# Schedule of the weight checks on the Scalar engine during the first feed-forward layer of a fused cross-attention and FFN kernel in raw Bass

A Trainium2 kernel in raw Bass, reviewed for correctness before it was run.

## The reference

~~~python
import numpy as np
import jax
import jax.numpy as jnp
def _softmax(x, axis=-1):
    return jax.nn.softmax(x, axis=axis)
def _gelu(x):
    return jax.nn.gelu(x, approximate=True)
def _silu(x):
    return jax.nn.silu(x)
def _sigmoid(x):
    return jax.nn.sigmoid(x)
def _layernorm(x, axis=-1, eps=1e-05):
    m = jnp.mean(x, axis=axis, keepdims=True)
    v = jnp.var(x, axis=axis, keepdims=True)
    return (x - m) / jnp.sqrt(v + eps)
def _scatter_add(tgt, idx, src, axis=0):
    return tgt.at[idx].add(src)
def _segment_sum(src, seg, n):
    return jax.ops.segment_sum(src, seg, n)
kernel_name = 'mk_xattn_ffn_d1_seqx_r4_f8169c'
def setup_inputs(seed: int=0):
    np.random.seed(seed)
    _w = jnp.asarray
    def _rec_inputs():
        import jax
        import jax.numpy as jnp
        _rk = jax.random.key(seed)
        x = -0.000125 + 0.9999 * jax.random.normal(jax.random.fold_in(_rk, 1), (8, 256, 256), jnp.float32)
        _lenS = 256 - jax.random.randint(jax.random.fold_in(_rk, 7), (8,), 0, max(1, 256 // 4) + 1, jnp.int32)
        _lenS2 = 120 - jax.random.randint(jax.random.fold_in(_rk, 8), (8,), 0, max(1, 120 // 4) + 1, jnp.int32)
        _ctx_1024P = jax.random.normal(jax.random.fold_in(_rk, 11), (8, 16, 256), jnp.float32)
        _ctx_1024c = jax.random.dirichlet(jax.random.fold_in(_rk, 511), 0.3 * jnp.ones((16,), jnp.float32), (8, 120))
        _ctx_1024t = jnp.einsum('bsk,bkd->bsd', _ctx_1024c, _ctx_1024P)
        _ctx_1024t = _ctx_1024t * jax.lax.rsqrt(jnp.mean(jnp.square(_ctx_1024t)) + 1e-12) * 0.953939
        ctx_1024 = -1.78809e-06 + 0.0312453 * (_ctx_1024t + 0.3 * jax.random.normal(jax.random.fold_in(_rk, 611), (8, 120, 256), jnp.float32))
        return (x, ctx_1024)
    x, ctx_1024 = _rec_inputs()
    def _L0_xattn_setup():
        import jax, jax.numpy as jnp
        import numpy as np
        E, T, H, F = (16, 512, 256, 1024)
        key = jax.random.key(seed)
        kx, k1, k2, k3 = jax.random.split(key, 4)
        s = 1.0 / np.sqrt(H)
        return {'x': jax.random.normal(kx, (E, T, H), dtype=jnp.float32), 'w1': jax.random.normal(k1, (E, F, H), dtype=jnp.float32) * s, 'v1': jax.random.normal(k2, (E, F, H), dtype=jnp.float32) * s, 'w2': jax.random.normal(k3, (E, F, H), dtype=jnp.float32) * s}
    _L0_xattn_all = _L0_xattn_setup()
    _L0_xattn_in = {k: v for k, v in _L0_xattn_all.items() if k in ()}
    del _L0_xattn_all
    def _L0_ffn_setup():
        import jax, jax.numpy as jnp
        import numpy as np
        D_IN, D_HID = (256, 1024)
        def _ternary(key, shape):
            return jax.random.randint(key, shape, -1, 2).astype(jnp.float32)
        def _tlin(x, w, s):
            return jnp.einsum('bsi,oi->bso', x, w) * s
        key = jax.random.key(seed)
        ks = jax.random.split(key, 12)
        inv = lambda fan: 1.0 / np.sqrt(fan).astype(np.float32)
        return {'x': jax.random.normal(ks[0], (4, 512, D_IN), dtype=jnp.float32), 'w1_w': _ternary(ks[1], (D_HID, D_IN)), 'w1_s': jax.random.uniform(ks[2], (D_HID,), dtype=jnp.float32) * inv(D_IN), 'w2_w': _ternary(ks[3], (D_HID, D_IN)), 'w2_s': jax.random.uniform(ks[4], (D_HID,), dtype=jnp.float32) * inv(D_IN), 'h1_w': _ternary(ks[5], (D_HID, D_HID)), 'h1_s': jax.random.uniform(ks[6], (D_HID,), dtype=jnp.float32) * inv(D_HID), 'h2_w': _ternary(ks[7], (D_HID, D_HID)), 'h2_s': jax.random.uniform(ks[8], (D_HID,), dtype=jnp.float32) * inv(D_HID), 'w3_w': _ternary(ks[9], (D_IN, D_HID)), 'w3_s': jax.random.uniform(ks[10], (D_IN,), dtype=jnp.float32) * inv(D_HID)}
    _L0_ffn_all = _L0_ffn_setup()
    _L0_ffn_in = {k: v for k, v in _L0_ffn_all.items() if k in ('w1_w', 'w1_s', 'w2_w', 'w2_s', 'h1_w', 'h1_s', 'h2_w', 'h2_s', 'w3_w', 'w3_s')}
    del _L0_ffn_all
    return {'x': x, 'ctx_1024': ctx_1024, 'L0_ffn_w1_w': _L0_ffn_in['w1_w'], 'L0_ffn_w1_s': _L0_ffn_in['w1_s'], 'L0_ffn_w2_w': _L0_ffn_in['w2_w'], 'L0_ffn_w2_s': _L0_ffn_in['w2_s'], 'L0_ffn_h1_w': _L0_ffn_in['h1_w'], 'L0_ffn_h1_s': _L0_ffn_in['h1_s'], 'L0_ffn_h2_w': _L0_ffn_in['h2_w'], 'L0_ffn_h2_s': _L0_ffn_in['h2_s'], 'L0_ffn_w3_w': _L0_ffn_in['w3_w'], 'L0_ffn_w3_s': _L0_ffn_in['w3_s']}
def reference(x, ctx_1024, L0_ffn_w1_w, L0_ffn_w1_s, L0_ffn_w2_w, L0_ffn_w2_s, L0_ffn_h1_w, L0_ffn_h1_s, L0_ffn_h2_w, L0_ffn_h2_s, L0_ffn_w3_w, L0_ffn_w3_s):
    import jax
    import jax.numpy as jnp
    def _L0_xattn_ref(x, w1, v1, w2):
        import jax, jax.numpy as jnp
        import numpy as np
        E, T, H, F = (16, 512, 256, 1024)
        x1 = jnp.einsum('eth,efh->etf', x, w1)
        x2 = jnp.einsum('eth,efh->etf', x, v1)
        h = jax.nn.gelu(x1, approximate=True) * x2
        return jnp.einsum('etf,efh->eth', h, w2)
    def _L0_ffn_ref(x, w1_w, w1_s, w2_w, w2_s, h1_w, h1_s, h2_w, h2_s, w3_w, w3_s):
        import jax, jax.numpy as jnp
        import numpy as np
        D_IN, D_HID = (256, 1024)
        def _ternary(key, shape):
            return jax.random.randint(key, shape, -1, 2).astype(jnp.float32)
        def _tlin(x, w, s):
            return jnp.einsum('bsi,oi->bso', x, w) * s
        h = jax.nn.silu(_tlin(x, w1_w, w1_s)) * _tlin(x, w2_w, w2_s)
        h = jax.nn.gelu(_tlin(h, h1_w, h1_s), approximate=False)
        h = jax.nn.gelu(_tlin(h, h2_w, h2_s), approximate=False)
        return _tlin(h, w3_w, w3_s)
    x = x + _L0_xattn_ref(_layernorm(x, axis=-1), ctx_1024, ctx_1024, ctx_1024)
    x = x + _L0_ffn_ref(_layernorm(x, axis=-1), L0_ffn_w1_w, L0_ffn_w1_s, L0_ffn_w2_w, L0_ffn_w2_s, L0_ffn_h1_w, L0_ffn_h1_s, L0_ffn_h2_w, L0_ffn_h2_s, L0_ffn_w3_w, L0_ffn_w3_s)
    return x
_drawn_inputs = setup_inputs
def setup_inputs(seed=0):
    import zlib
    import numpy as np
    out = dict(_drawn_inputs(seed))
    spreads = {}
    factors = {}
    for name, (base, spread) in spreads.items():
        noise = np.random.default_rng([zlib.crc32(name.encode()), seed]).standard_normal(out[name].shape)
        drawn = base * np.exp(spread * noise) if base else spread * noise
        out[name] = jnp.asarray(drawn.astype(out[name].dtype))
    for name, factor in factors.items():
        out[name] = (out[name] * factor).astype(out[name].dtype)
    return out
~~~

## The kernel before

This version deadlocked:

~~~text
DeadlockException: Deadlock detected!
simulate(): machine quiescent with 37 timeline(s) still parked — deadlock:
  core 0 I-138: parked on SemWait { wait: SyncWait { sync_type: semaphore, id: 134, ant_name: Some("s_mv1"), wait_mode: sem_ge_imm, wait_value: Some(3), wait_reg: None }, receive_overhead_ns: 35 }
  core 0 I-140: parked on DeviceAcquire { device: Engine { engine: Pool, component: WAIT_STAGE }, role: OTHER, parts: DeviceParts { mask: 65535, mode: 0 } }
  core 0 I-142: parked on DeviceAcquire { device: Engine { engine: Pool, component: WAIT_STAGE }, role: OTHER, parts: DeviceParts { mask: 65535, mode: 0 } }
  core 0 I-144: parked on DeviceAcquire { device: Engine { engine: Pool, component: WAIT_STAGE }, role: OTHER, parts: DeviceParts { mask: 65535, mode: 0 } }
  core 0 I-146: parked on DeviceAcquire { device: Engine { engine: Pool, component: WAIT_STAGE }, role: OTHER, parts: DeviceParts { mask: 65535, mode: 0 } }
  core 0 I-148: parked on DeviceAcquire { device: Engine { engine: Pool, component: WAIT_STAGE }, role: OTHER, parts: DeviceParts { mask: 65535, mode: 0 } }
  core 0 I-150: parked on DeviceAcquire { device: Engine { engine: Pool, component: WAIT_STAGE }, role: OTHER, parts: DeviceParts { mask: 65535, mode: 0 } }
  core 0 I-152: parked on DeviceAcquire { device: Engine { engine: Pool, component: WAIT_STAGE }, role: OTHER, parts: DeviceParts { mask: 65535, mode: 0 } }
[cut]
~~~

~~~python
import concourse.bass as bass
from concourse import mybir
from contextlib import ExitStack
NB = 8
TB = 256
D = 256
S = 120
F = 1024
NT = 4
TT = 512
EPS = 1e-5
SETS = [(0, 3), (3, 6), (6, 8)]
LOADS = [("w1", 0, 2), ("w2", 0, 2), ("h1", 0, 4), ("h1", 4, 4), ("h2", 0, 4), ("h2", 4, 4), ("w3", 0, 8)]
CHECKS = [(n, k0, k, 1) for n, k0, nk in LOADS[:6] for k in range(k0, k0 + nk)] + [("w3", 0, 0, 4), ("w3", 0, 4, 4)]
NC = len(CHECKS)
FLAGS = [(0, 0, 4), (6, 4, 8), (7, 8, 12), (6, 0, NC)]
def xattn_ffn(nc, x, ctx_tok, ctx_feat, w1, w2, h1, h2, w3, cols, s3, out):
    f32, f32r, u16, i32 = mybir.dt.float32, mybir.dt.float32r, mybir.dt.uint16, mybir.dt.int32
    bf16 = mybir.dt.bfloat16
    ALU, ACT = mybir.AluOpType, mybir.ActivationFunctionType
    AX = mybir.AxisListType
    ctx = ExitStack()
    with ctx:
        def sb(name, shape, dt, where=ctx):
            return where.enter_context(nc.sbuf_tensor(name, shape, dt))
        def sem(name):
            return ctx.enter_context(nc.semaphore(name))
        shapes = {"w1": [128, 2, F], "w2": [128, 2, F], "h1": [128, 8, F], "h2": [128, 8, F], "w3": [128, 8, D]}
        raw = {n: nc.dram_tensor(f"raw_{n}", sh, f32, kind="Internal").ap() for n, sh in shapes.items()}
        short = {n: sb(f"{n}_r", sh, f32r) for n, sh in shapes.items()}
        full = {n: w[:, :, :].bitcast(f32) for n, w in short.items()}
        dram = {"w1": w1, "w2": w2, "h1": h1, "h2": h2, "w3": w3}
        xs = sb("xs", [128, 16, D], f32)
        X = [sb(f"X{i}", [128, 2, TT], f32r) for i in range(2)]
        A = [sb(f"A{i}", [128, 8, TT], f32r) for i in range(2)]
        B = [sb(f"B{i}", [128, 8, TT], f32r) for i in range(2)]
        ct = sb("ct", [S, 2, D], f32)
        cf = sb("cf", [128, 2, 2, S], f32)
        xn = sb("xn", [128, 2, 2, D], f32)
        xt = sb("xt", [128, 2, 2, TB], f32)
        gl = sb("gl", [S, 2, TB], f32)
        hh = sb("hh", [S, 2, TB], f32)
        SL = sb("SL", [128, 2, TT], f32)
        junk = sb("junk", [128, 1024], bf16)
        ident = sb("ident", [128, 128], f32)
        ones = sb("ones", [128, 1], f32)
        mhalf = sb("mhalf", [128, 2], f32)
        sc = sb("sc", [128, 32], f32)
        s3b = sb("s3b", [128, D], f32)
        st = sb("st", [128, 2, 2, 6], f32)
        mv = sb("mv", [128, 2, 2, 2], f32)
        rs = sb("rs", [128, 2, 2], f32)
        fl = sb("fl", [128, NC], f32)
        ft = sb("ft", [1, 4], f32)
        P = [ctx.enter_context(nc.psum_tensor(f"P{i}", [128, 512], f32)) for i in range(8)]
        s_x = [sem(f"s_in{b}") for b in range(NB)]
        s_c = [sem(f"s_c{t}") for t in range(NT)]
        s_sc, s_s3 = sem("s_sc"), sem("s_s3")
        s_raw = {(n, k): sem(f"s_raw_{n}_{k}") for n, k, _ in LOADS}
        s_w = {(n, k): sem(f"s_{n}_{k}") for n, k, _ in LOADS}
        s_id, s_one, s_mh, s_ve = sem("s_id"), sem("s_one"), sem("s_mh"), sem("s_ve")
        s_st = [sem("s_st1"), sem("s_st2")]
        s_mv = [sem("s_mv1"), sem("s_mv2")]
        s_rs = [sem("s_rs1"), sem("s_rs2")]
        s_xn = [sem("s_xn1"), sem("s_xn2")]
        s_tr = [sem("s_tr1"), sem("s_tr2")]
        s_xt, s_gl, s_X0 = sem("s_xt"), sem("s_gl"), sem("s_X0")
        s_s, s_o = sem("s_s"), sem("s_o")
        s_h, s_x2, s_X1 = sem("s_h"), sem("s_x2"), sem("s_X1")
        s_fl, s_fv, s_fp, s_ft = sem("s_fl"), sem("s_fv"), sem("s_fp"), sem("s_ft")
        s_mm = [sem(f"s_mm{n}") for n in (1, 2, 3, 4)]
        s_sl, s_hp = sem("s_sl"), sem("s_hp")
        s_a0 = [sem(f"s_a0{n}") for n in (1, 2, 3)]
        s_gp = [None, sem("s_gp2"), sem("s_gp3")]
        s_a1 = [sem(f"s_a1{n}") for n in (1, 2, 3)]
        s_y, s_y2, s_out = sem("s_y"), sem("s_y2"), sem("s_out")
        x_v = x.rearrange("(b j p) d -> b p j d", j=2, p=128)
        out_v = out.rearrange("(b j p) d -> b p j d", j=2, p=128)
        def bank(t, i):
            return (34 * t + i) % 6
        def side(b):
            if b == 1:
                return P[4], P[5], P[4], P[5]
            return (P[7], P[6], P[7], P[6]) if b % 2 else (P[6], P[7], P[6], P[7])
        def arrived(eng, n, k):
            eng.wait_ge(s_w[n, k], 16)
        block = ctx.enter_context(nc.Block())
        @block.sync
        def _(eng):
            def load_x(b):
                eng.dma_start(xs[:, 2 * b:2 * b + 2, :], x_v[b]).then_inc(s_x[b], 16)
            def load_c(t):
                if t:
                    eng.wait_ge(s_o, 2 * t)
                eng.dma_start(cf[:, :, :, :], ctx_feat[:, :, 2 * t:2 * t + 2, :]).then_inc(s_c[t], 16)
                eng.dma_start(ct[:, :, :], ctx_tok[:, 2 * t:2 * t + 2, :]).then_inc(s_c[t], 16)
            def copy_w(i):
                n, k, nk = LOADS[i]
                eng.dma_start(raw[n][:, k:k + nk, :], dram[n][:, k:k + nk, :]).then_inc(s_raw[n, k], 16)
            def load_w(i):
                n, k, nk = LOADS[i]
                eng.wait_ge(s_raw[n, k], 16)
                eng.dma_start(full[n][:, k:k + nk, :], raw[n][:, k:k + nk, :]).then_inc(s_w[n, k], 16)
            load_x(0)
            load_c(0)
            load_x(1)
            copy_w(0)
            copy_w(1)
            load_w(0)
            load_w(1)
            eng.dma_start(sc[:, :], cols).then_inc(s_sc, 16)
            copy_w(2)
            copy_w(3)
            load_w(2)
            load_w(3)
            load_x(2)
            load_x(3)
            load_c(1)
            copy_w(4)
            for i in range(4, len(LOADS)):
                if i + 1 < len(LOADS):
                    copy_w(i + 1)
                load_w(i)
            eng.dma_start(s3b[:, :], s3.broadcast_to([128, D])).then_inc(s_s3, 16)
            for b in range(4, NB):
                load_x(b)
            for t in range(NT):
                if 2 <= t + 1 < NT:
                    load_c(t + 1)
                for half in range(2):
                    eng.wait_ge(s_y2, 2 * t + half + 1)
                    eng.dma_start(out_v[2 * t + half], xs[:, 4 * t + 2 * half:4 * t + 2 * half + 2, :]).then_inc(s_out, 16)
            eng.wait_ge(s_out, 16 * 2 * NT)
        @block.gpsimd
        def _(eng):
            eng.memset(mhalf[:, :], -0.5).then_inc(s_mh, 1)
            eng.memset(ident[:, :], 0.0).then_inc(s_id, 1)
            eng.wait_ge(s_id, 1)
            eng.affine_select(out=ident[:, :], in_=ident[:, :], compare_op=ALU.not_equal, fill=1.0,
                              base=0, pattern=[[-1, 128]], channel_multiplier=1).then_inc(s_id, 1)
            eng.memset(ones[:, :], 1.0).then_inc(s_one, 1)
            eng.wait_ge(s_mh, 1)
            def rstd(norm, b, n):
                eng.wait_ge(s_mv[norm], b + 1)
                eng.tensor_scalar(rs[:, norm, :], mv[:, norm, :, 1], EPS, None, ALU.add).then_inc(s_ve, 1)
                eng.wait_ge(s_ve, n)
                eng.tensor_tensor(rs[:, norm, :], rs[:, norm, :], mhalf[:, :], ALU.pow).then_inc(s_rs[norm], 1)
            n = 0
            for b in range(0, NB, 2):
                for norm in range(2):
                    for i in range(2):
                        n += 1
                        rstd(norm, b + i, n)
        @block.scalar
        def _(eng):
            checked = [0]
            def check(many):
                for _ in range(many):
                    c = checked[0]
                    n, k0, k, nk = CHECKS[c]
                    arrived(eng, n, k0)
                    if c:
                        eng.wait_ge(s_fl, c if c < 12 else c - 2)
                    eng.activation(junk[:, :].rearrange("p (k o) -> p k o", k=nk),
                                   full[n].bitcast(u16)[:, k:k + nk, 0::2],
                                   ACT.Copy, accum_out=fl[:, c:c + 1]).then_inc(s_fl, 1)
                    checked[0] += 1
            def copy_t(b):
                eng.wait_ge(s_tr[0], b + 1)
                if b >= 2:
                    eng.wait_ge(s_s, b - 1)
                eng.activation(xt[:, b % 2, :, :], side(b)[0][:, :].rearrange("p (c t) -> p c t", c=2),
                               ACT.Copy).then_inc(s_xt, 1)
            def act_s(b):
                eng.wait_ge(s_s, b + 1)
                if b >= 2:
                    eng.wait_ge(s_h, b - 1)
                eng.activation(gl[:, b % 2, :], side(b)[1][0:S, 0:TB], ACT.Gelu_apprx_tanh).then_inc(s_gl, 1)
            def first(b):
                eng.wait_ge(s_tr[1], b + 1)
                if b >= 2 and b % 2 == 0:
                    eng.wait_ge(s_mm[0], 16 * (b // 2))
                eng.activation(X[0][:, :, (b % 2) * TB:(b % 2 + 1) * TB], side(b)[3][:, :].rearrange("p (c t) -> p c t", c=2),
                               ACT.Copy).then_inc(s_X0, 1)
            def layer1(t):
                for m in range(9):
                    g = 8 * t + m
                    if m < 8:
                        eng.wait_ge(s_mm[0], 2 * g + 1)
                        if g >= 2:
                            eng.wait_ge(s_hp, g - 1)
                        eng.activation(SL[:, g % 2, :], P[bank(t, 2 * m)][:, :], ACT.Silu,
                                       scale=sc[:, m:m + 1]).then_inc(s_sl, 1)
                    if m >= 1:
                        g -= 1
                        eng.wait_ge(s_hp, g + 1)
                        eng.activation(A[0][:, m - 1, :], P[bank(t, 2 * m - 1)][:, :], ACT.Copy).then_inc(s_a0[0], 1)
                    if t == 0 and m in (4, 5, 6, 7):
                        check(1)
            def layer(t, q):
                n, (m0, m1) = 1 + q // 3, SETS[q % 3]
                dst = (B, A)[n - 1]
                for m in range(m0, m1):
                    p = P[bank(t, 8 + 8 * n + m)]
                    eng.wait_ge(s_mm[n], 8 * t + m + 1)
                    if n == 2 and m == 0:
                        eng.wait_ge(s_mm[1], 8 * t + 8)
                    eng.activation(dst[0][:, m, :], p[:, :], ACT.Gelu, scale=sc[:, 8 + 8 * n + m:9 + 8 * n + m]).then_inc(s_a0[n], 1)
                    eng.activation(p[:, :], p[:, :], ACT.Gelu, scale=sc[:, 8 + 8 * n + m:9 + 8 * n + m]).then_inc(s_gp[n], 1)
            copy_t(0)
            act_s(0)
            copy_t(1)
            act_s(1)
            first(0)
            check(4)
            first(1)
            eng.wait_ge(s_sc, 16)
            for t in range(NT):
                if t:
                    eng.wait_ge(s_mm[3], 2 * t)
                    eng.wait_ge(s_y2, 2 * t)
                layer1(t)
                if t == 0:
                    check(2)
                for q in range(6):
                    if q:
                        layer(t, q - 1)
                    if t + 1 < NT:
                        b = 2 * t + 2
                        if q == 0:
                            copy_t(b)
                            act_s(b)
                        if q == 1:
                            copy_t(b + 1)
                            act_s(b + 1)
                        if q == 2:
                            first(b)
                        if q == 3:
                            first(b + 1)
                    if t == 0 and q == 0:
                        checked[0] = 12
                    if t == 0 and q < 2:
                        check(5)
                layer(t, 5)
        @block.vector
        def _(eng):
            def stats(norm, b):
                if norm == 0:
                    eng.wait_ge(s_x[b], 16)
                for j in range(2):
                    eng.bn_stats(st[:, norm, j, :], xs[:, 2 * b + j, :]).then_inc(s_st[norm], 1)
                eng.wait_ge(s_st[norm], 2 * b + 2)
                if b:
                    eng.wait_ge(s_rs[norm], b)
                for j in range(2):
                    last = eng.bn_aggr(mv[:, norm, j, :], st[:, norm, j, :])
                last.then_inc(s_mv[norm], 1)
            def scale(norm, b):
                if norm == 0 and b >= 2:
                    eng.wait_ge(s_tr[1], b - 1)
                eng.wait_ge(s_mv[norm], b + 1)
                eng.wait_ge(s_rs[norm], b + 1)
                if norm == 1:
                    eng.wait_ge(s_tr[0], b + 1)
                for j in range(2):
                    last = eng.tensor_scalar(xn[:, b % 2, j, :], xs[:, 2 * b + j, :], mv[:, norm, j, 0:1],
                                             rs[:, norm, j:j + 1], ALU.subtract, ALU.mult)
                last.then_inc(s_xn[norm], 1)
            def gate(b):
                eng.wait_ge(s_gl, b + 1)
                if b >= 2:
                    eng.wait_ge(s_o, b - 1)
                eng.tensor_tensor(hh[:, b % 2, :], side(b)[1][0:S, 0:TB], gl[:, b % 2, :], ALU.mult).then_inc(s_h, 1)
            def resid(b):
                eng.wait_ge(s_o, b + 1)
                r = xs[:, 2 * b:2 * b + 2, :]
                eng.tensor_tensor(r, side(b)[2][:, :].rearrange("p (j d) -> p j d", j=2), r, ALU.add).then_inc(s_x2, 1)
                eng.wait_ge(s_x2, b + 1)
                stats(1, b)
            def second(b):
                eng.wait_ge(s_X0, b + 1)
                at = slice((b % 2) * TB, (b % 2 + 1) * TB)
                eng.tensor_tensor(X[1][:, :, at], side(b)[3][:, :].rearrange("p (c t) -> p c t", c=2),
                                  X[0][:, :, at].bitcast(f32), ALU.subtract).then_inc(s_X1, 1)
            def check(c):
                n, k0, k, _ = CHECKS[c]
                arrived(eng, n, k0)
                eng.tensor_reduce(fl[:, c:c + 1], full[n].bitcast(u16)[:, k, 0::2], AX.X, ALU.max).then_inc(s_fv, 1)
            def flag(i):
                eng.wait_ge(s_fp, i + 1)
                p, lo, hi = FLAGS[i]
                eng.tensor_reduce(ft[0:1, i:i + 1], P[p][0:1, lo:hi], AX.X, ALU.max).then_inc(s_ft, 1)
            def layer1(t):
                for m in range(9):
                    g = 8 * t + m
                    if m < 8:
                        p = P[bank(t, 2 * m + 1)]
                        eng.wait_ge(s_mm[0], 2 * g + 2)
                        eng.wait_ge(s_sl, g + 1)
                        eng.scalar_tensor_tensor(out=p[:, :], in0=p[:, :], scalar=sc[:, 8 + m:9 + m], in1=SL[:, g % 2, :],
                                                 op0=ALU.mult, op1=ALU.mult).then_inc(s_hp, 1)
                    if m >= 1:
                        g -= 1
                        eng.wait_ge(s_hp, g + 1)
                        eng.wait_ge(s_a0[0], g + 1)
                        eng.tensor_tensor(A[1][:, m - 1, :], P[bank(t, 2 * m - 1)][:, :], A[0][:, m - 1, :].bitcast(f32),
                                          ALU.subtract).then_inc(s_a1[0], 1)
                    if t == 0 and m == 7:
                        flag(1)
            def layer(t, q):
                n, (m0, m1) = 1 + q // 3, SETS[q % 3]
                dst = (B, A)[n - 1]
                for m in range(m0, m1):
                    p = P[bank(t, 8 + 8 * n + m)]
                    eng.wait_ge(s_gp[n], 8 * t + m + 1)
                    eng.wait_ge(s_a0[n], 8 * t + m + 1)
                    eng.tensor_tensor(dst[1][:, m, :], p[:, :], dst[0][:, m, :].bitcast(f32),
                                      ALU.subtract).then_inc(s_a1[n], 1)
            def layer4(t):
                for half in range(2):
                    i = 2 * t + half
                    p = P[bank(t, 32 + half)]
                    if i == 0:
                        eng.wait_ge(s_s3, 16)
                    eng.wait_ge(s_mm[3], i + 1)
                    for j in range(2):
                        last = eng.tensor_tensor(SL[:, half, j * D:(j + 1) * D], p[:, j * D:(j + 1) * D], s3b[:, :], ALU.mult)
                    last.then_inc(s_y, 1)
                    eng.wait_ge(s_y, i + 1)
                    r = xs[:, 2 * i:2 * i + 2, :]
                    eng.tensor_tensor(r, SL[:, half, :].rearrange("p (j d) -> p j d", j=2), r, ALU.add).then_inc(s_y2, 1)
            stats(0, 0)
            scale(0, 0)
            stats(0, 1)
            scale(0, 1)
            gate(0)
            resid(0)
            gate(1)
            scale(1, 0)
            resid(1)
            second(0)
            scale(1, 1)
            flag(0)
            second(1)
            eng.wait_ge(s_sc, 16)
            for t in range(NT):
                layer1(t)
                for q in range(6):
                    if q:
                        layer(t, q - 1)
                    if t == 0 and q == 0:
                        check(10)
                        check(11)
                        flag(2)
                    if t + 1 < NT:
                        b = 2 * t + 2
                        if q == 0:
                            stats(0, b)
                            scale(0, b)
                            stats(0, b + 1)
                            scale(0, b + 1)
                            gate(b)
                        if q == 1:
                            resid(b)
                            scale(1, b)
                            gate(b + 1)
                        if q == 2:
                            second(b)
                            resid(b + 1)
                            if t == 0:
                                flag(3)
                            scale(1, b + 1)
                        if q == 3:
                            second(b + 1)
                layer(t, 5)
                layer4(t)
        @block.tensor
        def _(eng):
            def turn(norm, b):
                if b == 0 and norm == 0:
                    eng.wait_ge(s_id, 2)
                eng.wait_ge(s_xn[norm], b + 1)
                dst = side(b)[3 if norm else 0]
                for c in range(2):
                    for j in range(2):
                        last = eng.transpose(dst[:, c * TB + j * 128:c * TB + (j + 1) * 128],
                                             xn[:, b % 2, j, c * 128:(c + 1) * 128], ident[:, :])
                last.then_inc(s_tr[norm], 1)
            def score(b):
                eng.wait_ge(s_c[b // 2], 32)
                eng.wait_ge(s_xt, b + 1)
                for c in range(2):
                    last = eng.matmul(side(b)[1][0:S, 0:TB], cf[:, c, b % 2, :], xt[:, b % 2, c, :],
                                      start=(c == 0), stop=(c == 1))
                last.then_inc(s_s, 1)
            def weigh(b):
                eng.wait_ge(s_h, b + 1)
                for j in range(2):
                    last = eng.matmul(side(b)[2][:, j * D:(j + 1) * D], hh[:, b % 2, j * 128:(j + 1) * 128],
                                      ct[:, b % 2, :], start=True, stop=True)
                last.then_inc(s_o, 1)
            def flag(i):
                p, lo, hi = FLAGS[i]
                eng.wait_ge(s_fl, hi if hi <= 8 else hi - 2)
                if hi > 8:
                    eng.wait_ge(s_fv, 2)
                eng.matmul(P[p][0:1, lo:hi], ones[:, :], fl[:, lo:hi], start=True, stop=True).then_inc(s_fp, 1)
            def attend(t, q, k):
                b = 2 * t + 2
                if (q, k) == (0, 4):
                    eng.wait_ge(s_X1, b)
                    turn(0, b)
                if (q, k) == (0, 6):
                    score(b)
                if (q, k) == (1, 3):
                    weigh(b)
                if (q, k) == (1, 5):
                    turn(0, b + 1)
                if (q, k) == (1, 7):
                    eng.wait_ge(s_x2, b + 1)
                    score(b + 1)
                if (q, k) == (2, 2):
                    eng.wait_ge(s_h, b + 2)
                    turn(1, b)
                if (q, k) == (2, 4):
                    weigh(b + 1)
                if (q, k) == (2, 6) and t == 0:
                    eng.wait_ge(s_X1, b + 1)
                    flag(3)
                if (q, k) == (3, 3):
                    eng.wait_ge(s_X1, b + 1)
                    turn(1, b + 1)
            def product(out_, a, r, start, stop):
                for h in range(2):
                    last = eng.matmul(out_, a[h], r[h], start=start and h == 0, stop=stop and h == 1)
                return last
            def free(t, i):
                n = 34 * t + i - 6
                if n < 0:
                    return
                tt, k = divmod(n, 34)
                if k < 16:
                    if k % 2 == 0:
                        eng.wait_ge(s_sl, 8 * tt + k // 2 + 1)
                    else:
                        eng.wait_ge(s_a1[0], 8 * tt + k // 2 + 1)
                elif k < 24:
                    eng.wait_ge(s_a1[1], 8 * tt + k - 16 + 1)
                elif k < 32:
                    eng.wait_ge(s_a1[2], 8 * tt + k - 24 + 1)
                else:
                    eng.wait_ge(s_y, 2 * tt + k - 32 + 1)
            def weight(n, general):
                w = (full if general else short)[n]
                return lambda k, at: [w[:, k, at]] * 2
            def parts(act, general):
                def of(k, at):
                    both = [a[:, k, at] for a in act]
                    return [a.bitcast(f32) for a in both] if general else both
                return of
            def layer1(t, general):
                xp = parts(X, general)
                for m in range(8):
                    if t == 0 and m == 7:
                        flag(1)
                    for v, n in enumerate(("w1", "w2")):
                        free(t, 2 * m + v)
                        for k in range(2):
                            last = product(P[bank(t, 2 * m + v)][:, :], weight(n, general)(k, slice(m * 128, (m + 1) * 128)),
                                           xp(k, slice(0, TT)), k == 0, k == 1)
                        last.then_inc(s_mm[0], 1)
            def layer(t, n, general, steps=range(24)):
                w, src = weight(("h1", "h2")[n - 1], general), parts((A, B)[n - 1], general)
                for s, (m0, m1) in enumerate(SETS):
                    for k in range(8):
                        if 8 * s + k not in steps:
                            continue
                        if s == 0:
                            eng.wait_ge(s_a1[n - 1], 8 * t + k + 1)
                        for m in range(m0, m1):
                            i = 8 + 8 * n + m
                            if k == 0:
                                free(t, i)
                            last = product(P[bank(t, i)][:, :], w(k, slice(m * 128, (m + 1) * 128)),
                                           src(k, slice(0, TT)), k == 0, k == 7)
                            if k == 7:
                                last.then_inc(s_mm[n], 1)
                        if t + 1 < NT:
                            attend(t, 3 * (n - 1) + s, k)
            def layer4(t, general):
                w, src = weight("w3", general), parts(A, general)
                for half in range(2):
                    free(t, 32 + half)
                    for j in range(2):
                        for k in range(8):
                            if half == 0 and j == 0:
                                eng.wait_ge(s_a1[2], 8 * t + k + 1)
                            o = (2 * half + j) * 128
                            last = product(P[bank(t, 32 + half)][:, j * D:(j + 1) * D], src(k, slice(o, o + 128)),
                                           w(k, slice(0, D)), k == 0, k == 7)
                    last.then_inc(s_mm[3], 1)
            def either(i, work):
                eng.wait_ge(s_ft, i + 1)
                v = eng.value_load(ft[0:1, i:i + 1].bitcast(i32))
                with eng.If(v != 0):
                    work(True)
                with eng.Else():
                    work(False)
            turn(0, 0)
            score(0)
            turn(0, 1)
            weigh(0)
            score(1)
            turn(1, 0)
            weigh(1)
            eng.wait_ge(s_one, 1)
            flag(0)
            turn(1, 1)
            for n, k, _ in LOADS[:2]:
                arrived(eng, n, k)
            eng.wait_ge(s_X1, 2)
            either(0, lambda g: layer1(0, g))
            arrived(eng, "h1", 0)
            either(1, lambda g: layer(0, 1, g, range(4)))
            flag(2)
            arrived(eng, "h1", 4)
            either(2, lambda g: layer(0, 1, g, range(4, 24)))
            for n, k, _ in LOADS[4:]:
                arrived(eng, n, k)
            def rest(g):
                layer(0, 2, g)
                layer4(0, g)
                for t in range(1, NT):
                    eng.wait_ge(s_X1, 2 * t + 2)
                    layer1(t, g)
                    layer(t, 1, g)
                    layer(t, 2, g)
                    layer4(t, g)
            either(3, rest)
_INS = ["x", "ctx_tok", "ctx_feat", "w1", "w2", "h1", "h2", "w3", "cols", "s3"]
def kernel(x, ctx_1024, L0_ffn_w1_w, L0_ffn_w1_s, L0_ffn_w2_w, L0_ffn_w2_s, L0_ffn_h1_w, L0_ffn_h1_s,
           L0_ffn_h2_w, L0_ffn_h2_s, L0_ffn_w3_w, L0_ffn_w3_s):
    import numpy as np
    import concourse.bacc as bacc
    from concourse.bass_utils import run_bass_kernel_spmd
    def by_input(w):
        w = np.asarray(w)
        return w.T.reshape(-1, 128, w.shape[0]).transpose(1, 0, 2)
    c = np.asarray(ctx_1024)
    arrays = {
        "x": np.asarray(x).reshape(NB * TB, D),
        "ctx_tok": c.transpose(1, 0, 2),
        "ctx_feat": c.reshape(NB, S, 2, 128).transpose(3, 2, 0, 1),
        "w1": by_input(L0_ffn_w1_w), "w2": by_input(L0_ffn_w2_w),
        "h1": by_input(L0_ffn_h1_w), "h2": by_input(L0_ffn_h2_w),
        "w3": by_input(L0_ffn_w3_w),
        "cols": np.concatenate([np.asarray(s).reshape(8, 128).T for s in
                                (L0_ffn_w1_s, L0_ffn_w2_s, L0_ffn_h1_s, L0_ffn_h2_s)], axis=1),
        "s3": np.asarray(L0_ffn_w3_s).reshape(1, D),
    }
    nc = bacc.Bacc("TRN2", target_bir_lowering=False, num_devices=1)
    given, args = {}, []
    for name in _INS:
        a = np.ascontiguousarray(arrays[name])
        given[f"in_{name}"] = a
        args.append(nc.dram_tensor(f"in_{name}", a.shape, mybir.dt.from_np(a.dtype), kind="ExternalInput").ap())
    args.append(nc.dram_tensor("out", (NB * TB, D), mybir.dt.float32, kind="ExternalOutput").ap())
    xattn_ffn(nc, *args)
    r = run_bass_kernel_spmd(nc, [given], core_ids=[0])
    return r.results[0]["out"].reshape(NB, TB, D)
~~~

## The change

The kernel runs layernorm, cross-attention, a second layernorm and a four-layer ternary FFN. Attention for the next token tile is interleaved into the FFN matmuls of the current one. Weights are tested on chip for exactness in the short float format, and flags choose between a fast and a general matmul path. The change runs the four checks of the first `h1` half one step earlier in the Scalar engine's `layer1` loop, so that all eight check results exist when TensorE reaches `flag(1)` ahead of its last column block.

~~~diff
--- before.py
+++ after.py
@@ -194,9 +194,9 @@
                     if m >= 1:
                         g -= 1
                         eng.wait_ge(s_hp, g + 1)
                         eng.activation(A[0][:, m - 1, :], P[bank(t, 2 * m - 1)][:, :], ACT.Copy).then_inc(s_a0[0], 1)
-                    if t == 0 and m in (4, 5, 6, 7):
+                    if t == 0 and m in (3, 4, 5, 6):
                         check(1)
             def layer(t, q):
                 n, (m0, m1) = 1 + q // 3, SETS[q % 3]
                 dst = (B, A)[n - 1]
~~~

## The check

The check is the build for the chip, then a run in the instruction-level simulator with its race detector on. The run must end, and the outputs must be finite and agree with the reference within bounds. The ways it can end:

A. it passes
B. a data race: two accesses to the same memory (SBUF, PSUM or DRAM) that nothing orders, a PSUM bank conflict among them
C. a semaphore race: a wait that different increments can meet, or an increment or clear that is not ordered with a wait and can change what the wait sees
D. deadlock or hang: instructions wait on each other for ever, whether the build finds the cycle, the simulator stops, or the run times out
E. NaN or inf turns up in an output or on the way
F. wrong values: finite, but they differ from the reference by more than the check allows
G. a read of memory that was never written or still holds another tile's data, or an access out of bounds
H. the build refuses the kernel: no space, an operand or instruction that the hardware rules do not allow, or a check of the builder such as low-precision accumulation
I. the chip stops the program with an error

## The review, before the run

**The cycle that was reported.** In TensorE's `layer1`, `flag(1)` stands before the m=7 products and waits `s_fl >= 8`. Four checks run before the loop.
- Old code: the eighth check came after Scalar's m=7 Silu, which waits `s_mm[0] >= 15`. That needs an m=7 product, so the two waited on each other.
- New code: checks follow m=3, 4, 5, 6. The last needs `s_mm[0] >= 13` (m=6, first product) and `s_hp >= 6` (Vector's m=5). Neither depends on `flag(1)`, so `s_fl` reaches 8 and the cycle is gone.

**Later counts.**
- `flag(2)` needs `s_fl >= 10` (4+4+2) and `s_fv >= 2`. `flag(3)` needs 20, from two further `check(5)` calls after `checked[0] = 12`. Both are met.
- Pool's `rstd` order matches Vector's `stats` order.
- `load_c(2)` and `load_c(3)` come after `s_y2` of the previous tile and before the scores that need them.
- `free` follows 34 banks per tile modulo 6, and each release is produced by earlier work.
- No second cycle was found.

**Buffers found ordered.**
- `xn`: `scale` waits `s_tr`.
- `xt`: `copy_t` waits `s_s`. `gl`: `act_s` waits `s_h`. `hh`: `gate` waits `s_o`.
- `X`: `first` waits `s_mm[0]` at even b.
- `A`, `B`: `s_mm[1]`, `s_mm[3]`, and in-order TensorE.
- `SL`: `s_hp` and `s_y2`. `cf`, `ct`: `s_o`.
- `fl`, `ft`: their own counts, with `either` waiting `s_ft`.

**Side banks P[6] and P[7], tile t=0, b=2.** `side(2)` is (P6, P7, P6, P7) and `side(3)` is (P7, P6, P7, P6).
- (0,4) `turn(0,2)` to P6: `flag(1)` was read, since `either(1)` waited on `s_ft`. Safe.
- (0,6) `score(2)` to P7: `flag(2)` was read. Safe.
- (1,3) `weigh(2)` to P6: `copy_t(2)` is covered by `s_xt` in `score(2)`. Safe.
- (1,5) `turn(0,3)` to P7: `gate(2)` is covered by `s_h >= 3`. Safe.
- (1,7) `score(3)` to P6: `s_x2 >= 3`. Safe.
- (2,2) `turn(1,2)` to `side(2)[3]` = P7: `copy_t(3)` is covered by `s_xt >= 4`. Safe.
- (2,4) `weigh(3)` to `side(3)[2]` = P7: **not ordered**.

P7 still holds the transposed second norm of b=2. `first(2)` reads it on Scalar and `second(2)` reads it on Vector. `weigh(3)` waits only `eng.wait_ge(s_h, b + 1)`, which is `s_h >= 4`. The line before `turn(1, b)`, `eng.wait_ge(s_h, b + 2)`, already passed that value.

Vector runs `gate(b + 1)` at q=1 and `second(b)` at q=2, so `s_h` says nothing about `second`. Between (2,2) and (2,4) TensorE has no wait: `free` acts only at k=0 and `s_a1` only in set 0. The wait `s_X1 >= b + 1` comes first at (2,6), after the overwrite.

`weigh` writes all 512 columns on 128 partitions, exactly what `first` reads. The timing is also bad: Scalar runs the second `check(5)` and six Gelu activations before `first(2)`, while TensorE needs only a few matmul steps. `X[0]` would probably receive attention output in place of normalized input. The same pair recurs for b=4/5 and b=6/7.

The Trainium skill's PSUM page says two engines on one bank and quadrant must be kept apart by semaphores; none does so here. The surrounding waits would fit `turn(1, b)` landing in P6 for even b, but the tuple in `side` says P7.

The old run stopped before Vector's `stats(0, 2)`, so this stretch had never executed.

**Other risks.** Shapes and dtypes are unchanged from a version that built. Low halves of ternary weights are zero, so the fast branch is taken. If the race went unreported, wrong values would follow.

**Least trust:** `weigh(b + 1)` at (2, 4) against `first(b)` and `second(b)`.

A 6%, B 82%, C 2%, D 3%, E 1%, F 4%, G 1%, H 0.5%, I 0.5%

Forecast: B.

## The result

The version failed with a data race.

~~~text
PsumBankConflict: PSUM bank conflict (core 0): Activation READ(P7) and the earlier PE WRITE(P7) both use PSUM bank 7, partitions 0-31, and nothing orders them: the earlier instruction is PE instruction #227 and engine Activation is only synchronized with PE instructions through #217. Two engines may not access one 2048-byte PSUM bank within the same 32-partition quadrant at the same time, reads included and whether or not their bytes overlap (here partitions 0-127 on PE and 0-127 on Activation): the bank is one single-ported RAM per partition and the hardware does not arbitrate. On trn2 the NEFF runs to completion and NRT reports TRAINIUM_NC_ERROR_TYPE_PSUM_COLLISION (NRT_EXEC_COMPLETED_WITH_ERR, code 1004), a colliding read can return corrupted data and a colliding Activation or DVE write is mostly dropped; measured for every pairing of a PE write, an Activation read or write and a DVE read or write in one block, clean across quadrants and across banks. Order the two with a semaphore wait, or put them on different banks. (neuron-cc's scheduler fences such pairs, in a pass concourse does not run; Tile serializes the accesses to each PSUM bank.)
Prior Instruction I-1915 :  PE Matmult out=[dt.float32@P7_set+256:[[512, 128], [1, 256]]] in=[dt.float32@ct_set+256:[[512, 120], [1, 256]], dt.float32@hh_set+384:[[512, 120], [1, 128]]] start_tensor_calc=True stop_tensor_calc=True tile_size=(128, 128) tile_position=(0, 0)  update:S[s_o]++1
Current Instruction I-329 : ACT Activation wait:S[s_mm1]>=16 out=[dt.float32r@X0_set:[[1024, 128], [512, 2], [1, 256]]] in=[dt.float32@P7_set:[[512, 128], [1, 512]], 0, 1, 0] func=ActivationFunctionType.Copy  update:S[s_X0]++1
~~~

## The repair

A later version passed the same check. Against the failing version:

~~~diff
--- before.py
+++ after.py
@@ -81,7 +81,7 @@
         def side(b):
             if b == 1:
                 return P[4], P[5], P[4], P[5]
-            return (P[7], P[6], P[7], P[6]) if b % 2 else (P[6], P[7], P[6], P[7])
+            return (P[7], P[6], P[7], P[7]) if b % 2 else (P[6], P[7], P[6], P[6])
         def arrived(eng, n, k):
             eng.wait_ge(s_w[n, k], 16)
         block = ctx.enter_context(nc.Block())
@@ -428,7 +428,6 @@
                     eng.wait_ge(s_X1, b + 1)
                     flag(3)
                 if (q, k) == (3, 3):
-                    eng.wait_ge(s_X1, b + 1)
                     turn(1, b + 1)
             def product(out_, a, r, start, stop):
                 for h in range(2):
~~~

## Which parts matter

Each of these was run through the same check:

- only the part of the repair at lines 84 to 84 (from `return (P[7], P[6], P[7], P[6]) if b % 2 else (P[6], P[7], P[6], P[7])`) of the failing version: passed the check
- only the part of the repair at lines 431 to 431 (from `eng.wait_ge(s_X1, b + 1)`) of the failing version: failed with a data race, as before

## Why

**The fault.** The tuple in `side` is at fault: `return (P[7], P[6], P[7], P[6]) if b % 2 else (P[6], P[7], P[6], P[7])`. For even b, the fourth entry (second-norm transpose) is P7. For odd b other than 1, the third entry (attention output) is also P7. The schedule writes the second before the readers of the first are known to be done.

**The two instructions.** The PE instruction writes `P7_set+256` and reads `hh_set+384` and `ct_set+256`. In `weigh`, 384 = 256·1 + 128·1, so b is odd and j = 1. The Activation is a Copy from all 512 columns of P7 into the first half of `X0`, with `S[s_mm1]>=16`. In `first`, that wait is `16 * (b // 2)` for even b, so b = 2. The partner is `weigh(3)`, at (2, 4) of t = 0.

**The count.** Counting only matmuls and transposes on TensorE:
- The prologue issues 25.
- `layer1(0)` issues 64 plus `flag(1)`, reaching 90.
- Set 0 issues 48, plus `flag(2)`, `turn(0, 2)` and `score(2)` (1+4+2), reaching 145.
- Set 1 issues 48 plus `weigh(2)`, `turn(0, 3)` and `score(3)` (2+4+2), reaching 201.
- Set 2 issues 12 for k = 0 to 2, reaching 213. `turn(1, 2)` then ends at 217.
- k = 3 and k = 4 issue 4 each, reaching 225. `weigh(3)` is 226 and 227.

This matches the message: PE instruction #227, with Activation synchronized through #217. `first(2)` learns of the last transpose through `s_tr[1]`, and of nothing later.

In the other direction, `weigh(3)` waits only `eng.wait_ge(s_h, b + 1)`, which is 4. `turn(1, 2)` had already waited for 4 through `eng.wait_ge(s_h, b + 2)`. That count comes from `gate(3)`, which Vector runs before `second(2)`. On Scalar, the second `check(5)` and six Gelu activations stand before `first(2)`. The next wait on `s_X1` comes at (2, 6).

**The printed change.** Moving the checks to m = 3 to 6 does not touch these banks. The earlier version had the same tuple, but its Pool was parked on `s_mv1` >= 3, so block 2 never got this far.

**The repair.** Line 84 alone passed, and it is the cure. The fourth entry becomes P6 for even b and P7 for odd b other than 1, so the second transpose of each block but block 1 goes where its own attention output was.
- `turn(1, 2)` in P6: `score(3)` lay there, and `s_h` >= 4 shows `gate(3)` has read it.
- `weigh(3)` in P7: `turn(0, 3)` lay there, and `copy_t(3)` is covered by the `s_xt` wait of `score(3)`.
- `flag(3)` in P6: it is behind the existing `s_X1` wait at (2, 6).
- `turn(1, 3)` in P7: `resid(3)` precedes `scale(1, 3)` on Vector, so `s_xn[1]` >= 4 covers it.
- The next block's `turn(0, b)` waits `eng.wait_ge(s_X1, b)`, which protects the reads of the last transposes.

This separates the accesses by bank, so it does not merely silence the check.

Dropping `eng.wait_ge(s_X1, b + 1)` at (3, 3) does not cure the fault; alone it failed as before. That wait shows that `second(b)` is done, and under either tuple `second(b)` reads the other side bank than the one `turn(1, b + 1)` writes (P7 against P6 before, P6 against P7 now), so that write does not need it.

**Not settled.** The tool stopped at the Scalar read. Whether `second(2)` on Vector would also have been reported, and what the outputs would have been, was not run. Keeping the old tuple and adding an `s_X1` >= b + 1 wait before `weigh(b + 1)` at (2, 4) was also not run.

## On a chip

Yes. By the code, the attention output can replace the transposed norm in P7 before `first(2)` or `second(2)` reads it, which gives wrong values even if the accesses never coincide. Where they do coincide, the Trainium skill's PSUM page says the hardware does not arbitrate, reports a collision (status 1004) and can return wrong data to the reader; no chip run is shown.

## The review in hindsight

The review was right in both letter and cause. It named `weigh(3)` at (2, 4) against `first(2)` and `second(2)` in P7, and the tool reported the pair `weigh(3)` and `first(2)`.

The deciding step was walking P6 and P7 through the (q, k) slots in order up to (2, 4) and asking, at each write, which reader of the previous contents the wait covers. At (2,4) it saw that `s_h >= 4` had already been passed at (2,2) and that Vector runs `gate(b + 1)` before `second(b)`. The repeated wait therefore proved nothing about the new occupant.

It also noted that "The surrounding waits would fit `turn(1, b)` landing in P6 for even b, but the tuple in `side` says P7". The run with line 84 alone confirmed this. It did not stop once the deadlock was seen to be gone, and it reasoned that the old run had ended before this stretch.

## What to carry to other kernels

When a change clears a deadlock, review the code behind the old stopping point as new, because the run that deadlocked did not reach it. For each PSUM bank shared by several stages, list its occupants in issue order and, at each write, name the wait that proves every engine has finished reading the previous occupant. A wait for a count that the same engine has already waited for, with no clear or decrement in between, adds no order. Where the waits and the bank table disagree, correcting the bank table may be enough, as it was here.
